# A change to a kernel

A Trainium2 kernel in Tile. Each change is traced through the code before it is run; then its result is given, and at the end why.

## The inputs

From the reference program:

~~~python
kernel_name = 'mk_recurrent_d1_jaxref_r4_6749d9'
~~~

The reference program's inputs, by name, type and shape:

~~~text
L0_attn_x: float32 [8, 512, 512]
L0_attn_Wq: float32 [512, 512]
L0_attn_bq: float32 [512]
L0_attn_Wk: float32 [512, 512]
L0_attn_bk: float32 [512]
L0_attn_Wv: float32 [512, 512]
L0_attn_bv: float32 [512]
L0_attn_Wo: float32 [512, 512]
L0_attn_bo: float32 [512]
L0_ffn_SU_ug: float32 [512]
L0_ffn_SU_dp: float32 [2048]
L0_ffn_Wscale_ug: float32 [4096]
L0_ffn_Wscale_dp: float32 [512]
L0_ffn_W_up: float32 [2048, 512]
L0_ffn_W_gate: float32 [2048, 512]
L0_ffn_W_down: float32 [512, 2048]
~~~

## The kernel

This version passes the check below.

~~~python
from contextlib import ExitStack, contextmanager
import concourse.bass as bass
import concourse.tile as tile
from concourse import mybir
from concourse.masks import make_identity
from concourse._compat import with_exitstack
F32 = mybir.dt.float32
AF = mybir.ActivationFunctionType
ALU = mybir.AluOpType
PSUM = bass.MemoryType.PSUM
DRAM = bass.MemoryType.DRAM
P1, P2, P7, P3, P4, P5, P6 = range(7)
@with_exitstack
def kernel_body(
    ctx: ExitStack,
    tc: tile.TileContext,
    x: bass.AP,
    wq_t: bass.AP,
    wk_t: bass.AP,
    wv_t: bass.AP,
    wo_t: bass.AP,
    wup_t: bass.AP,
    wgate_t: bass.AP,
    wdown_t: bass.AP,
    cols: bass.AP,
    bo: bass.AP,
    wscale_dp: bass.AP,
    out: bass.AP,
):
    nc = tc.nc
    P = 128
    B, L, D = x.shape
    FF = wup_t.shape[1]
    KD = D // P
    NT = L // P
    NF = FF // P
    NG = NF // 2
    NU = NG // 2
    H = L // 2
    EPS = 1e-5
    QSCALE = 32 ** -0.5
    const = ctx.enter_context(tc.tile_pool(name="const", bufs=1))
    xop = ctx.enter_context(tc.tile_pool(name="xop", bufs=1))
    xip = ctx.enter_context(tc.tile_pool(name="xip", bufs=1))
    hop = ctx.enter_context(tc.tile_pool(name="hop", bufs=2))
    wpool = ctx.enter_context(tc.tile_pool(name="wpool", bufs=4))
    xin = ctx.enter_context(tc.tile_pool(name="xin", bufs=1))
    t8 = ctx.enter_context(tc.tile_pool(name="t8", bufs=6))
    snap = ctx.enter_context(tc.tile_pool(name="snap", bufs=6))
    small = ctx.enter_context(tc.tile_pool(name="small", bufs=2))
    ps = ctx.enter_context(tc.tile_pool(name="ps", bufs=2, space=PSUM))
    dram = ctx.enter_context(tc.tile_pool(name="dram", bufs=1, space=DRAM))
    @contextmanager
    def background(behind=150):
        at = tc.cur_priority
        tc.cur_priority = at + behind
        yield
        tc.cur_priority = at
    cols_sb = const.tile([P, cols.shape[1]], F32, tag="cols", name="cols_sb")
    offs = {}
    at = 0
    for name, n in (
        ("bq", KD), ("bk", KD), ("bv", KD), ("su_ug", KD),
        ("su_dp", NF), ("w_up", NF), ("w_gate", NF),
    ):
        offs[name] = at
        at += n
    def col(name, i, n=1):
        return cols_sb[:, offs[name] + i : offs[name] + i + n]
    bo_r = const.tile([P, D], F32, tag="bo_r", name="bo_r")
    wsc_r = const.tile([P, P], F32, tag="wsc_r", name="wsc_r")
    ident = const.tile([P, P], F32, tag="ident", name="ident")
    had = const.tile([P, P], F32, tag="had", name="had")
    ones = const.tile([P, 1], F32, tag="ones", name="ones")
    su_ug = const.tile([P, KD], F32, tag="su_ug", name="su_ug")
    su_dp = const.tile([P, NF], F32, tag="su_dp", name="su_dp")
    def load_x(b, t=None, parts=1):
        if t is None:
            t = xin.tile([P, 3, 7, P], F32, tag="x", name=f"x_{b}")
            t = t.rearrange("p c s e -> p (c s e)")[:, : NT * D].rearrange("p (n d) -> p n d", n=NT)
        n = NT // parts
        for i in range(0, NT, n):
            nc.sync.dma_start(
                t[:, i : i + n], x[b, i * P : (i + n) * P, :].rearrange("(n p) d -> p n d", p=P)
            )
        return t
    def layernorm(b, xt, parts=1):
        n = NT // parts
        for i in range(0, NT, n):
            mv = small.tile([P, n, 2], F32, tag="mv", name=f"mv_{b}_{i}")
            for t in range(n):
                st = small.tile([P, 6], F32, tag="st", name=f"st_{b}_{i}_{t}")
                nc.vector.bn_stats(st, xt[:, i + t, :])
                nc.vector.bn_aggr(mv[:, t, :], st)
            rstd = small.tile([P, n], F32, tag="rstd", name=f"rstd_{b}_{i}")
            nc.vector.tensor_scalar(rstd, mv[:, :, 1], EPS, None, ALU.add)
            nc.scalar.activation(rstd, rstd, AF.Sqrt)
            nc.vector.reciprocal(rstd, rstd)
            for t in range(n):
                nc.vector.tensor_scalar(
                    xt[:, i + t, :], xt[:, i + t, :], mv[:, t, 0:1], rstd[:, t : t + 1],
                    ALU.subtract, ALU.mult,
                )
    def new_x(p, pool):
        return pool.tile([P, 7, 4, H], F32, tag="h" if pool is hop else "xo", name=f"xo_{p}")
    def new_inner(p):
        return xip.tile([P, 7, 3, H], F32, tag="xi", name=f"xi_{p}")
    def transposed(b, xt, xo):
        s = b % 2
        for t in range(NT):
            pt = ps.tile([P, KD, P], F32, tag="t", name=f"pt_{b}_{t}")
            for c in range(KD):
                nc.tensor.transpose(pt[:, c, :], xt[:, t, c * P : (c + 1) * P], ident)
            q = 2 * (t // 2)
            o = xo[:, :, q : q + 2, t % 2 * P : t % 2 * P + P]
            if s == 0:
                nc.scalar.copy(o[:, P1 : P2 + 1], pt.rearrange("p (h j) t -> p h j t", h=2))
            else:
                b12, b22 = pt[:, 0:2], pt[:, 2:4]
                nc.scalar.copy(o[:, P3], b22)
                nc.vector.tensor_tensor(o[:, P5], b12, o[:, P1], ALU.subtract)
                nc.vector.tensor_tensor(o[:, P6], b22, o[:, P5], ALU.subtract)
                nc.vector.tensor_tensor(o[:, P7], o[:, P3], b12, ALU.subtract)
        if s == 1:
            o = xo
            nc.vector.tensor_tensor(o[:, P4], o[:, P2], o[:, P6], ALU.subtract)
    def inner_tokens(xo, xi):
        nc.vector.tensor_tensor(xi[:, :, P5 - P4], xo[:, :, P7], xo[:, :, P1], ALU.subtract)
        nc.vector.tensor_tensor(xi[:, :, P6 - P4], xo[:, :, P3], xi[:, :, P5 - P4], ALU.subtract)
        nc.vector.tensor_tensor(xi[:, :, 0], xo[:, :, P2], xi[:, :, P6 - P4], ALU.subtract)
    def inner_t3(xo, factors):
        for i in factors:
            nc.vector.tensor_tensor(xo[:, i, P7], xo[:, i, P3], xo[:, i, P7], ALU.subtract)
    def inner_factor(xo, xi, i):
        return lambda k: xo[:, i, k] if k < P4 else xi[:, i, k - P4]
    def encode_tokens(eng, o):
        eng.tensor_tensor(o[..., P5, :], o[..., P7, :], o[..., P1, :], ALU.subtract)
        eng.tensor_tensor(o[..., P6, :], o[..., P3, :], o[..., P5, :], ALU.subtract)
        eng.tensor_tensor(o[..., P4, :], o[..., P2, :], o[..., P6, :], ALU.subtract)
        eng.tensor_tensor(o[..., P7, :], o[..., P3, :], o[..., P7, :], ALU.subtract)
    def encode_weights(eng, w):
        w = w.rearrange("p j s e -> p s j e") if len(w.shape) == 4 else w
        eng.tensor_tensor(w[:, P5], w[:, P7], w[:, P4], ALU.add)
        eng.tensor_tensor(w[:, P6], w[:, P5], w[:, P1], ALU.subtract)
        eng.tensor_tensor(w[:, P3], w[:, P2], w[:, P6], ALU.subtract)
        eng.tensor_tensor(w[:, P7], w[:, P1], w[:, P7], ALU.subtract)
    kept = {}
    inner = {}
    def new_w(name):
        return wpool.tile([P, 2, 7, P], F32, tag="w", name=f"w_{name}")
    def keep_w(name, w):
        d = dram.tile([P, 2 * 7 * P], F32, tag=f"d_{name}", name=f"d_{name}")
        nc.sync.dma_start(d, w.rearrange("p j s e -> p (j s e)"))
        kept[name] = d
        return w
    def stream_w(name):
        w = new_w("%s_%s" % (name[0], name[1] if type(name[1]) is int else "%d_%d" % name[1]))
        if name[0] == "gu":
            u, i = name[1]
            nc.sync.dma_start(w, inner[u][:, i])
        elif name[0] == "down":
            h, i = name[1]
            w = by_factor(w, 4)
            nc.sync.dma_start(w, wd[h][:, i])
        else:
            nc.sync.dma_start(flat(w), kept["%s_%d" % name])
            if name[0] == "o":
                w = by_factor(w)
        return w
    def raw_w(name, src, n0, dn, step, c0, dc):
        w = new_w(name)
        for a in range(2):
            tiles = src[:, c0 + a * dc : c0 + a * dc + P].rearrange("(n p) e -> p n e", p=P)
            for b in range(2):
                n = n0 + b * dn
                place = (P1, P2, P7, P4)[2 * a + b]
                nc.sync.dma_start(w[:, :, place, :], tiles[:, n : n + step + 1 : step])
        return w
    def flat(w):
        return w.rearrange("p j s e -> p (j s e)")
    def by_factor(w, n=1):
        w = flat(w) if len(w.shape) == 4 else w
        w = w[:, : 7 * n * 2 * P] if n == 1 else w[:, : n * 2 * P]
        return w.rearrange("p (s e) -> p s e", e=2 * P)
    def rows_w(w, src, n0, dn):
        for a in range(2):
            for b in range(2):
                n = n0 + b * dn
                nc.sync.dma_start(
                    w[:, (P1, P2, P7, P4)[2 * a + b]], src[n * P : (n + 1) * P, a * 2 * P : (a + 1) * 2 * P]
                )
    wd = [dram.tile([P, 7, 4, 2 * P], F32, tag=f"d_down_{h}", name=f"d_down_{h}") for h in range(2)]
    def down_w(u, j):
        t = t8.tile([P, 2, 7, P], F32, tag="t", name=f"wd_{u}_{j}")
        w = by_factor(t)
        rows_w(w, wd_f, u + NU * j, NG)
        def encode():
            encode_weights(nc.vector, w)
            nc.sync.dma_start(wd[u // 2][:, :, 2 * (u % 2) + j], w)
        at(8, encode)
    def inner_w(m, u, w0, w1):
        if u not in inner:
            inner[u] = dram.tile([P, 7, 2, 7, P], F32, tag=f"d_gu_{u}", name=f"d_gu_{u}")
        d = inner[u][:, :, ("gate", "up").index(m)]
        def store(c, t):
            nc.sync.dma_start(d[:, :, c, :], t)
        store(P1, w0[:, 0])
        store(P2, w0[:, 1])
        store(P4, w1[:, 1])
        t = xin.tile([P, 3, 7, P], F32, tag="x", name=f"s_{m}_{u}")
        nc.vector.tensor_tensor(t[:, 0], w1[:, 0], w1[:, 1], ALU.add)
        store(P5, t[:, 0])
        nc.vector.tensor_tensor(t[:, 1], t[:, 0], w0[:, 0], ALU.subtract)
        store(P6, t[:, 1])
        nc.vector.tensor_tensor(t[:, 2], w0[:, 1], t[:, 1], ALU.subtract)
        store(P3, t[:, 2])
        def s3():
            with background():
                nc.vector.tensor_tensor(t[:, 0], w0[:, 0], w1[:, 0], ALU.subtract)
                store(P7, t[:, 0])
        at(7, s3)
    agenda = []
    now = [0, 0]
    def at(place, fn):
        agenda.append((now[0] + place, now[1], fn))
        now[1] += 1
    def advance(n):
        end = now[0] + n
        while agenda and min(agenda)[0] < end:
            step = min(agenda, key=lambda e: e[:2])
            agenda.remove(step)
            now[0] = max(now[0], step[0])
            step[2]()
        now[0] = end
    def drain():
        advance(max([0] + [e[0] + 1 - now[0] for e in agenda]))
    def bank(tag, name, n):
        return ps.tile([P, n, L // n], F32, tag=tag, bufs={"px": 3, "py": 1, "pz": 2}[tag], name=f"{tag}_{name}")
    def group(name, ws, rhs, dst, then, bias=(None, None)):
        n = len(ws)
        u = n
        def product(p, i, first):
            for k in range(n):
                r = rhs(k, i)
                nc.tensor.matmul(
                    p.rearrange("p a t -> p (a t)") if len(r.shape) == 2 else p, ws[k][:, i, :], r,
                    start=(first and k == 0), stop=(k == n - 1), skip_group_check=True,
                )
        def snapshot(what, i):
            s = snap.tile([P, L], F32, tag="s", name=f"{what}_{name}")
            b = bias[min(i, 1)]
            p = px.rearrange("p a t -> p (a t)")
            if b is None:
                nc.scalar.copy(s, p)
            else:
                nc.scalar.activation(s, p, AF.Identity, bias=b)
            return s
        def output(i, s, p):
            nc.vector.tensor_tensor(dst[i], s, p.rearrange("p a t -> p (a t)"), ALU.add)
        px, py, pz = (bank(t, name, 2) for t in ("px", "py", "pz"))
        sums = {}
        def p1():
            product(px, P1, True)
            sums["a"] = snapshot("sa", 0)
        def p2():
            product(py, P2, True)
            output(0, sums["a"], py)
        def p6():
            product(px, P6, False)
            sums["b"] = snapshot("sb", 1)
        def p7():
            product(pz, P7, True)
        def p5():
            product(px, P5, False)
            sums["c"] = snapshot("sc", 2)
            output(2, sums["c"], pz)
        def p3():
            product(px, P3, False)
        def p4():
            product(pz, P4, False)
            output(1, sums["b"], pz)
            then(px.rearrange("p a t -> p (a t)"))
        at(0, p1)
        at(u, p2)
        at(3 * u, p6)
        at(5 * u, p7)
        at(6 * u, p5)
        at(9 * u, p3)
        at(11 * u, p4)
        advance(7 * u)
        between()
    def token_groups(name, n, tok, wts, dst, add=None, early=None, done=None):
        px, py, pz = {}, {}, {}
        sums, ws = {}, {}
        def product(p, i, g, first, ks=None):
            if i not in ws:
                ws[i] = wts(i)
            for k in ks or range(n):
                t = tok(k, i)
                for c in range(2):
                    nc.tensor.matmul(
                        p[:, c], t[:, (2 * g + c) * P : (2 * g + c + 1) * P], ws[i](k),
                        start=(first and k == 0 and c == 0), stop=(k == n - 1), skip_group_check=True,
                    )
        def read(what, o, a, s, g):
            if o is None:
                o = snap.tile([P, 2, 2 * P], F32, tag="s", name=f"{what}_{name}_{g}")
            if add is None:
                nc.scalar.copy(o, px[g])
            else:
                nc.vector.tensor_tensor(o, px[g], add(a, s, g), ALU.add)
            return o
        def output(o, p, a, s, g):
            nc.vector.tensor_tensor(dst(a, s, g), o, p, ALU.add)
            if done:
                done(a, s, g)
        def p1(g, ks=None):
            if g not in px:
                px[g] = bank("px", f"{name}_{g}", 2)
            product(px[g], P1, g, True, ks)
            if ks is None or n - 1 in ks:
                sums["a", g] = read("sa", None, 0, 0, g)
        def p7(g, ks=None):
            if g not in pz:
                pz[g] = bank("pz", f"{name}_{g}", 2)
            product(pz[g], P7, g, True, ks)
        def p2(g):
            py[g] = bank("py", f"{name}_{g}", 2)
            product(py[g], P2, g, True)
            output(sums["a", g], py[g], 0, 0, g)
        def p6(g):
            product(px[g], P6, g, False)
            sums["b", g] = read("sb", None, 1, 0, g)
        def p5(g):
            product(px[g], P5, g, False)
            s = read("sc", None, 1, 1, g)
            output(s, pz[g], 1, 1, g)
        def p3(g):
            product(px[g], P3, g, False)
            read("", dst(0, 1, g), 0, 1, g)
            if done:
                done(0, 1, g)
        def p4(g):
            product(pz[g], P4, g, False)
            output(sums["b", g], pz[g], 1, 0, g)
        steps = [(p, g) for p in (p1, p7) for g in range(2)]
        place = 0
        if early:
            a, b = range(early), range(early, n)
            for p, g in steps:
                at(place, lambda p=p, g=g: p(g, a))
                place += early
            place = max([place] + [e[0] - now[0] for e in agenda])
            for p, g in steps:
                at(place, lambda p=p, g=g: p(g, b))
                place += n - early
            steps = []
        steps += [(p2, 0), (p6, 0), (p2, 1), (p6, 1)]
        steps += [(p, g) for p in (p5, p3, p4) for g in range(2)]
        for p, g in steps:
            at(place, lambda p=p, g=g: p(g))
            place += n
        advance(place)
        between()
    def block_product(name, w, x, out, add, done):
        px, py, pz = (bank(t, name, 2) for t in ("px", "py", "pz"))
        sums = {}
        def product(p, i, first):
            for lane in range(2):
                nc.tensor.matmul(
                    p[:, lane], w[:, lane, i, :], x(i),
                    start=(first and lane == 0), stop=True, skip_group_check=True,
                )
        def read(what, m, q):
            s = snap.tile([P, 2, H], F32, tag="s", name=f"{what}_{name}")
            if add is None:
                nc.scalar.copy(s, px)
            else:
                nc.vector.tensor_tensor(s, px, add[:, m, :, q], ALU.add)
            return s
        def p1():
            product(px, P1, True)
            sums["a"] = read("sa", 0, 0)
        def p2():
            product(py, P2, True)
            nc.vector.tensor_tensor(out[:, 0, :, 0], sums["a"], py, ALU.add)
        def p7():
            product(pz, P7, True)
        def p6():
            product(px, P6, False)
            sums["b"] = read("sb", 1, 0)
        def p5():
            product(px, P5, False)
            sums["c"] = read("sc", 1, 1)
            nc.vector.tensor_tensor(out[:, 1, :, 1], sums["c"], pz, ALU.add)
        def p3():
            product(px, P3, False)
            if add is None:
                nc.scalar.copy(out[:, 0, :, 1], px)
            else:
                nc.vector.tensor_tensor(out[:, 0, :, 1], px, add[:, 0, :, 1], ALU.add)
        def p4():
            product(pz, P4, False)
            nc.vector.tensor_tensor(out[:, 1, :, 0], sums["b"], pz, ALU.add)
            if done:
                done()
        for place, fn in ((0, p1), (2, p2), (3, p7), (4, p6), (8, p5), (12, p3), (13, p4)):
            at(place, fn)
        advance(7)
    def x_rhs(xo):
        return lambda k, i: xo[:, i, k : k + 3 : 2, :]
    def attention(p, xo, get_w, behind):
        n = iter(range(6))
        co = hop.tile([P, 2, 7, L], F32, tag="h", name=f"co_{p}")
        def project(m, g, then):
            w = get_w(m, g)
            r = t8.tile([P, 2, 2, L], F32, tag="t", name=f"{m}_{p}_{g}")
            b = (col("b" + m, g), col("b" + m, g + 2))
            def whole(px):
                nc.scalar.activation(r[:, 0, 1], px, AF.Identity, bias=b[0])
                then(r)
            group(
                f"{m}_{p}_{g}", [w[:, 0], w[:, 1]], x_rhs(xo),
                (r[:, 0, 0], r[:, 1, 0], r[:, 1, 1]), whole, b,
            )
            behind.get(next(n), lambda: None)()
        def elu_plus_one(r, name):
            neg = t8.tile([P, 2, 2, L], F32, tag="t", name=f"neg_{name}")
            for h in range(2):
                nc.scalar.activation(neg[:, h], r[:, h], AF.Relu, scale=-1.0)
                nc.scalar.activation(neg[:, h], neg[:, h], AF.Exp, scale=-1.0)
                nc.vector.scalar_tensor_tensor(r[:, h], r[:, h], 1.0, neg[:, h], ALU.add, ALU.max)
        def heads(g):
            phi = {}
            def with_k(k):
                phi["k"] = k
                elu_plus_one(k, f"k_{p}_{g}")
            def with_v(v):
                k = phi["k"]
                for h in range(2):
                    nc.gpsimd.tensor_tensor(v[:, h], v[:, h], k[:, h], ALU.mult)
                    for s in range(2):
                        nc.vector.tensor_tensor_scan(
                            k[:, h, s], ones.to_broadcast([P, L]), v[:, h, s], 0.0, ALU.mult, ALU.add
                        )
            def with_q(q):
                k = phi["k"]
                elu_plus_one(q, f"q_{p}_{g}")
                for h in range(2):
                    nc.vector.scalar_tensor_tensor(
                        co[:, g, h : h + 3 : 2, :], k[:, h], QSCALE, q[:, h], ALU.mult, ALU.mult
                    )
                encode_tokens(nc.gpsimd, co[:, g])
            project("k", g, with_k)
            project("v", g, with_v)
            project("q", g, with_q)
        for g in range(2):
            heads(g)
        return co
    def put_by(name, t):
        d = dram.tile([P, NT * D], F32, tag=f"d_{name}", name=f"d_{name}")
        nc.sync.dma_start(d, t.rearrange("p n d -> p (n d)"))
        kept[name] = d
    def fetch(name):
        t = t8.tile([P, NT, D], F32, tag="t", name=name)
        nc.sync.dma_start(t.rearrange("p n d -> p (n d)"), kept[name])
        return t
    def block(t, a, g):
        return t[:, 2 * g : 2 * g + 2, a * 2 * P : (a + 1) * 2 * P]
    def project_out(p, co, get_w):
        ws = [get_w("o", k) for k in range(2)]
        r = [t8.tile([P, NT, D], F32, tag="t", name=f"o_{p}_{s}") for s in range(2)]
        def bias(a, s, g):
            return bo_r[:, a * 2 * P : (a + 1) * 2 * P].unsqueeze(1).to_broadcast([P, 2, 2 * P])
        token_groups(
            f"o_{p}", 2, lambda k, i: co[:, k, i, :], lambda i: lambda k: ws[k][:, i],
            lambda a, s, g: block(r[s], a, g), bias,
        )
        for s in range(2):
            put_by(f"s_{p}_{s}", r[s])
    def gate(p, f, xo, get_w):
        w = get_w("gate", f)
        g = t8.tile([P, 2, 2, L], F32, tag="t", name=f"g_{p}_{f}")
        def with_gate(px):
            nc.scalar.activation(g[:, 0, 0], g[:, 0, 0], AF.Silu, scale=col("w_gate", f))
            nc.scalar.activation(g[:, 0, 1], px, AF.Silu, scale=col("w_gate", f))
            nc.scalar.activation(g[:, 1], g[:, 1], AF.Silu, scale=col("w_gate", f + NG))
        group(
            f"gate_{p}_{f}", [w[:, 0], w[:, 1]], x_rhs(xo),
            (g[:, 0, 0], g[:, 1, 0], g[:, 1, 1]), with_gate,
        )
        return g
    def up(p, f, g, xo, ho, get_w):
        w = get_w("up", f)
        r = t8.tile([P, 2, 2, L], F32, tag="t", name=f"u_{p}_{f}")
        def with_up(px):
            nc.gpsimd.tensor_tensor(ho[:, P1], g[:, 0, 0], r[:, 0, 0], ALU.mult)
            nc.vector.tensor_tensor(ho[:, P7], g[:, 0, 1], px, ALU.mult)
            nc.gpsimd.tensor_tensor(ho[:, P2 : P3 + 1 : 2], g[:, 1], r[:, 1], ALU.mult)
            encode_tokens(nc.gpsimd, ho)
        group(
            f"up_{p}_{f}", [w[:, 0], w[:, 1]], x_rhs(xo),
            (r[:, 0, 0], r[:, 1, 0], r[:, 1, 1]), with_up,
        )
    def hidden_unit(p, u, x, ho, get_w, last):
        def new(name):
            return t8.tile([P, 2, 2, 2, H], F32, tag="t", name=f"{name}_{p}_{u}")
        def outer(i, out, add=None, done=None):
            w = get_w("gu", (u, i))
            block_product(f"gu_{p}_{u}_{i}", w, x(i), out, add, done)
        def whole(t, lane):
            return t[:, :, lane].rearrange("p m q t -> p m (q t)")
        def sub(eng, c, a, b):
            eng.tensor_tensor(ho[:, :, c], ho[:, :, a], ho[:, :, b], ALU.subtract)
        def gated(t, a, s, eng):
            g = whole(t, 0)
            for m in range(2):
                nc.scalar.activation(g[:, m], g[:, m], AF.Silu, scale=col("w_gate", u + m * NU + a * NG))
            eng.tensor_tensor(ho[:, :, (P1, P7, P2, P3)[2 * a + s]], g, whole(t, 1), ALU.mult)
        eng = nc.vector if last else nc.gpsimd
        ra, rv, ru1 = new("a"), new("v"), new("u1")
        rest = {}
        def with_u1():
            rest["u3"] = r = new("u3")
            for m in range(2):
                nc.gpsimd.tensor_tensor(r[:, m], ru1[:, m], rv[:, m], ALU.add)
        def with_r():
            for m in range(2):
                nc.gpsimd.tensor_tensor(rv[:, m], rv[:, m], rr[:, m], ALU.add)
            gated(rv, 1, 1, nc.gpsimd)
        def with_c12():
            gated(rest["u3"], 0, 1, eng)
            sub(eng, P5, P7, P1)
            sub(eng, P6, P3, P5)
            sub(eng, P7, P3, P7)
        def with_c21():
            gated(ru1, 1, 0, eng)
            sub(eng, P4, P2, P6)
        outer(P1, ra)
        outer(P5, rv)
        outer(P6, ru1, ra, with_u1)
        outer(P2, ra, ra, lambda: gated(ra, 0, 0, nc.gpsimd))
        rr = new("r")
        outer(P7, rr, ru1, with_r)
        while "u3" not in rest:
            advance(1)
        outer(P3, rest["u3"], rest["u3"], with_c12)
        outer(P4, ru1, rr, with_c21)
    def down(p, half, hos, get_w, ds=None, ss=None, ys=None):
        if half == 0:
            ds = [t8.tile([P, NT, D], F32, tag="t", name=f"dn_{p}_{s}") for s in range(2)]
        parts = {}
        def gated(a, s, g):
            d, r, y = (block(t[s], a, g) for t in (ds, ss, ys))
            nc.scalar.activation(d, d, AF.Silu)
            last = p == B // 2 - 1 and (a, s) == (1, 0)
            (nc.vector if last else nc.gpsimd).tensor_tensor(r, r, d, ALU.mult)
            nc.vector.tensor_tensor(y, y, r, ALU.add)
            parts[s, g] = parts.get((s, g), 0) + 1
            if parts[s, g] == 2:
                nc.sync.dma_start(
                    out[2 * p + s, 2 * g * P : (2 * g + 2) * P].rearrange("(n p) d -> p n d", p=P),
                    ys[s][:, 2 * g : 2 * g + 2],
                )
        def wts(i):
            w = get_w("down", (half, i))
            return lambda k: w[:, k]
        def at_ds(a, s, g):
            return block(ds[s], a, g)
        token_groups(
            f"dn_{p}_{half}", 4, lambda k, i: hos[k // 2][:, k % 2, i, :], wts, at_ds,
            at_ds if half else None, 3 if p == 0 else 2, gated if half else None,
        )
        if half == 0:
            for s in range(2):
                put_by(f"d_{p}_{s}", ds[s])
    def load_y(p, s):
        y = t8.tile([P, NT, D], F32, tag="t", name=f"y_{p}_{s}")
        nc.sync.dma_start(y, x[2 * p + s].rearrange("(n p) d -> p n d", p=P))
        return y
    def butterfly(eng, dst, src, h):
        s = src.rearrange("p (a t h) e -> p a t h e", t=2, h=h)
        d = dst.rearrange("p (a t h) e -> p a t h e", t=2, h=h)
        eng.tensor_tensor(d[:, :, 0], s[:, :, 0], s[:, :, 1], ALU.add)
        eng.tensor_tensor(d[:, :, 1], s[:, :, 0], s[:, :, 1], ALU.subtract)
    def folded_w(name, src, f):
        w = raw_w(f"{name}_{f}", src, 0, 2, 1, f * P, NG * P)
        places = (slice(P1, P7 + 1, 2), slice(P2, P4 + 1, 3))
        rs = []
        def butterflies():
            t = t8.tile([P, 2, 2, 2, 2, P], F32, tag="t", name=f"r_{name}_{f}")
            r2, r = t[:, 0], t[:, 1]
            rs.append(r)
            a, b = (w[:, :, place, :] for place in places)
            nc.vector.tensor_tensor(r2[:, 0], a, b, ALU.add)
            nc.vector.tensor_tensor(r2[:, 1], a, b, ALU.subtract)
            nc.vector.tensor_tensor(r[:, :, 0], r2[:, :, 0], r2[:, :, 1], ALU.add)
            nc.vector.tensor_tensor(r[:, :, 1], r2[:, :, 0], r2[:, :, 1], ALU.subtract)
        def fold():
            for b in range(2):
                p = ps.tile([P, 2, 2, P], F32, tag="t", name=f"pw_{name}_{f}_{b}")
                tc.keep_in_program_order(
                    nc.tensor.matmul(
                        p.rearrange("p j a e -> p (j a e)"), had,
                        rs[0][:, b].rearrange("p j a e -> p (j a e)"), start=True, stop=True,
                    )
                )
                for j in range(2):
                    nc.scalar.activation(
                        w[:, j, places[b], :], p[:, j], AF.Copy, scale=su_ug[:, 2 * b + j : 2 * b + j + 1]
                    )
            encode_weights(nc.vector, w)
            folded[name, f] = w
            if f >= NU:
                with background():
                    inner_w(name, f - NU, folded[name, f - NU], w)
        return w, [(10, butterflies), (5, fold)]
    folded = {}
    wd_f = dram.tile([FF, D], F32, tag="wd_f", name="wd_f")
    def down_tiles(rs):
        n = NF * P
        r = [rs[:, i * n : (i + 1) * n].rearrange("p (c e) -> p c e", c=NF) for i in range(2)]
        return r + [rs[:, 2 * n : 2 * n + n // 2].rearrange("p (c e) -> p c e", c=NF)]
    def load_down(o, rs):
        r = rs[o % 2]
        nc.sync.dma_start(r, wdown_t[:, o * P : (o + 1) * P].rearrange("(c p) e -> p c e", p=P))
        nc.sync.dma_start(wsc_r, wscale_dp[o * P : (o + 1) * P].partition_broadcast(P))
    def butterflies_down(o, rs):
        r, r2 = rs[o % 2], rs[2]
        nc.vector.tensor_tensor(r, r, wsc_r.unsqueeze(1).to_broadcast([P, NF, P]), ALU.mult)
        for e in range(2):
            half = r[:, :, e * P // 2 : (e + 1) * P // 2]
            butterfly(nc.vector, r2, half, 8)
            butterfly(nc.vector, half, r2, 4)
            butterfly(nc.vector, r2, half, 2)
            butterfly(nc.vector, half, r2, 1)
        return r
    def fold_down(o, r):
        for a in range(NF // 4):
            p = ps.tile([P, 4, P], F32, tag="t", name=f"pwd_{o}_{a}")
            tc.keep_in_program_order(
                nc.tensor.matmul(
                    p.rearrange("p c e -> p (c e)"), had,
                    r[:, 4 * a : 4 * a + 4].rearrange("p c e -> p (c e)"), start=True, stop=True,
                )
            )
            for c in range(4):
                nc.scalar.activation(
                    r[:, 4 * a + c], p[:, c], AF.Copy, scale=su_dp[:, 4 * a + c : 4 * a + c + 1]
                )
        nc.sync.dma_start(wd_f[:, o * P : (o + 1) * P].rearrange("(c p) e -> p c e", p=P), r)
    sources = {"q": wq_t, "k": wk_t, "v": wv_t}
    def first_w(m, g):
        if m == "gate":
            return folded_w(m, wgate_t, g)
        if m == "up":
            return folded_w(m, wup_t, g)
        name, eng = f"{m}_{g}", nc.gpsimd
        if m == "o":
            t = new_w(name)
            w = by_factor(t)
            rows_w(w, wo_t, g, 2)
        else:
            t = w = raw_w(name, sources[m], 0, 2, 1, g * P, 2 * P)
        def encode():
            encode_weights(eng, w)
            keep_w(name, t)
        return w, [(5, encode)]
    def later_w(m, g):
        return stream_w((m, g)), []
    queue = []
    def list_attention(first, p, between=()):
        keys = [(m, g) for g in range(2) for m in ("k", "v", "q")]
        queue.extend((first, *key) for key in keys[:1] + list(between) + keys[1:])
    def list_ffn(first, out_first, out):
        o = [(out_first, "o", g) for g in range(2)] if out else []
        for u in range(NU):
            if first:
                keys = [(True, m, f) for m in ("gate", "up") for f in (u, u + NU)]
                keys[2:2] = o
            else:
                keys = [(False, "gu", (u, i)) for i in (P1, P5, P6, P2, P7, P3, P4)] + o
            o = []
            queue.extend(keys)
            if u % 2:
                queue.extend((False, "down", (u // 2, i)) for i in (P1, P7, P2, P6, P5, P3, P4))
    list_attention(True, 0)
    list_attention(False, 1, [("o", 0), ("o", 1)])
    queue[7:9] = [(True, "o", 0), (True, "o", 1)]
    list_ffn(True, False, True)
    list_ffn(False, False, False)
    for p in range(2, B // 2):
        list_attention(False, p)
        list_ffn(False, False, True)
    ahead = []
    def ask(n):
        while queue and len(ahead) < n:
            first, m, g = queue.pop(0)
            w, steps = (first_w if first else later_w)(m, g)
            ahead.append({"key": (m, g), "w": w, "steps": steps, "traced": 0, "asked": 0, "place": 0})
    def step_of(e):
        def step():
            if e["traced"] < len(e["steps"]):
                e["traced"] += 1
                e["steps"][e["traced"] - 1][1]()
        return step
    def get_w(m, g):
        ask(3)
        e = ahead.pop(0)
        w = e["w"]
        assert e["key"] == (m, g), (e["key"], m, g)
        for _ in e["steps"]:
            step_of(e)()
        for i, e in enumerate(ahead):
            left = i > 0 and e["key"][0] != "o"
            while e["asked"] < len(e["steps"]) - left:
                e["place"] = max(now[0] + e["steps"][e["asked"]][0], e["place"] + 4)
                at(e["place"] - now[0], step_of(e))
                e["asked"] += 1
        return w
    xs = [load_x(b, t8.tile([P, NT, D], F32, tag="t", name=f"x_{b}"), parts=2) for b in range(2)]
    nc.scalar.dma_start(cols_sb, cols)
    nc.scalar.dma_start(bo_r, bo.partition_broadcast(P))
    make_identity(nc, ident)
    had2 = t8.tile([P, P], F32, tag="t", name="had2")
    src = ident
    for i in range(7):
        dst = had if i % 2 == 0 else had2
        s = src.rearrange("p (a t h) -> p a t h", t=2, h=1 << i)
        d = dst.rearrange("p (a t h) -> p a t h", t=2, h=1 << i)
        nc.gpsimd.tensor_tensor(d[:, :, 0, :], s[:, :, 0, :], s[:, :, 1, :], ALU.add)
        nc.gpsimd.tensor_tensor(d[:, :, 1, :], s[:, :, 0, :], s[:, :, 1, :], ALU.subtract)
        src = dst
    x0 = new_x(0, hop)
    for b in range(2):
        layernorm(b, xs[b], parts=2)
        transposed(b, xs[b], x0)
    nc.vector.memset(ones, 1.0)
    nc.vector.tensor_scalar(su_ug, col("su_ug", 0, KD), D ** -0.5, None, ALU.mult)
    nc.vector.scalar_tensor_tensor(
        su_dp, col("su_dp", 0, NF), FF ** -0.5, col("w_up", 0, NF), ALU.mult, ALU.mult
    )
    rs = down_tiles(xip.tile([P, 7 * 3 * H], F32, tag="xi", name="rd"))
    rd = {}
    groups = [0]
    plan = {}
    for o, (n, a, b) in enumerate(((0, 1, 3), (3, 5, 7), (6, 8, 10), (9, 11, 13))):
        plan.setdefault(n, []).append(lambda o=o: load_down(o, rs))
        plan.setdefault(a, []).append(lambda o=o: rd.update({o: butterflies_down(o, rs)}))
        plan.setdefault(b, []).append(lambda o=o: fold_down(o, rd[o]))
    for n, u, j in ((14, 0, 0), (15, 0, 1), (15, 1, 0), (16, 1, 1), (22, 2, 0), (23, 2, 1), (24, 3, 0), (25, 3, 1)):
        plan.setdefault(n, []).append(lambda u=u, j=j: down_w(u, j))
    def between():
        for step in plan.pop(groups[0], []):
            with background():
                step()
        groups[0] += 1
    def tokens(b, xo):
        t = load_x(b)
        layernorm(b, t)
        transposed(b, t, xo)
    def ffn(p, xo, xi, first, co, after):
        hos = []
        for u in range(NU):
            if first:
                gs = [gate(p, f, xo, get_w) for f in (u, u + NU)]
                if u == 0 and co is not None:
                    project_out(p, co, get_w)
                ho = hop.tile([P, 2, 7, L], F32, tag="h", name=f"ho_{p}_{u}")
                for m in range(2):
                    up(p, u + m * NU, gs[m], xo, ho[:, m], get_w)
            else:
                ho = hop.tile([P, 2, 7, L], F32, tag="h", name=f"ho_{p}_{u}")
                hidden_unit(p, u, lambda i: inner_factor(xo, xi, i), ho, get_w, u % 2 == 1)
                if u == 0 and co is not None:
                    project_out(p, co, get_w)
            hos.append(ho)
            if u == 1:
                down(p, 0, hos, get_w)
                hos = []
            after.get(u, lambda: None)()
        ds, ss = [], []
        for s in range(2):
            ds.append(fetch(f"d_{p}_{s}"))
            ss.append(fetch(f"s_{p}_{s}"))
        ys = [load_y(p, s) for s in range(2)]
        down(p, 1, hos, get_w, ds, ss, ys)
        drain()
    held = {}
    def load_next(p):
        held["x"] = [load_x(2 * p + s) for s in range(2)]
        for s in range(2):
            layernorm(2 * p + s, held["x"][s])
    def transpose_next(p):
        held["xo"] = new_x(p, xop)
        for s in range(2):
            transposed(2 * p + s, held["x"][s], held["xo"])
    d_x0 = dram.tile([P, 7 * 4 * H], F32, tag="d_x0", name="d_x0")
    def put_x0():
        nc.sync.dma_start(d_x0, x0.rearrange("p i k t -> p (i k t)"))
    def fetch_x0():
        held["xo"] = xo = new_x(0, xop)
        nc.sync.dma_start(xo.rearrange("p i k t -> p (i k t)"), d_x0)
        held["xi"] = xi = new_inner(0)
        with background():
            inner_tokens(xo, xi)
            inner_t3(xo, range(7))
    x1 = new_x(1, xop)
    def next_tokens(b):
        with background(40):
            tokens(b, x1)
    co0 = attention(0, x0, get_w, {0: lambda: next_tokens(2), 1: put_x0, 2: lambda: next_tokens(3)})
    co1 = attention(1, x1, get_w, {0: lambda: project_out(0, co0, get_w)})
    ffn(1, x1, None, True, co1, {3: fetch_x0})
    ffn(0, held["xo"], held["xi"], False, None, {2: lambda: load_next(2), 3: lambda: transpose_next(2)})
    for p in range(2, B // 2):
        xo, xi = held["xo"], new_inner(p)
        with background():
            inner_tokens(xo, xi)
        co = attention(p, xo, get_w, {})
        inner_t3(xo, (P1, P5, P6, P2, P7))
        at(9, lambda: inner_t3(xo, (P3, P4)))
        more = p + 1 < B // 2
        ffn(
            p, xo, xi, False, co,
            {2: lambda: load_next(p + 1), 3: lambda: transpose_next(p + 1)} if more else {},
        )
_OUT = (8, 512, 512)
def kernel(**inputs):
    import numpy as np
    import concourse.bacc as bacc
    from concourse.bass_utils import run_bass_kernel_spmd
    a = {k[3:]: np.asarray(v) for k, v in inputs.items()}
    def columns(v):
        return v.reshape(-1, 128).T
    laid = {
        "x": a["attn_x"],
        "wq_t": a["attn_Wq"].T,
        "wk_t": a["attn_Wk"].T,
        "wv_t": a["attn_Wv"].T,
        "wo_t": a["attn_Wo"].T,
        "wup_t": a["ffn_W_up"].T,
        "wgate_t": a["ffn_W_gate"].T,
        "wdown_t": a["ffn_W_down"].T,
        "cols": np.concatenate(
            [
                columns(a[n])
                for n in (
                    "attn_bq", "attn_bk", "attn_bv", "ffn_SU_ug", "ffn_SU_dp", "ffn_Wscale_ug",
                )
            ],
            axis=1,
        ),
        "bo": a["attn_bo"],
        "wscale_dp": a["ffn_Wscale_dp"],
    }
    nc = bacc.Bacc("TRN2", target_bir_lowering=False, num_devices=1)
    arrays, args = {}, []
    for name, v in laid.items():
        v = np.ascontiguousarray(v)
        arrays[f"in_{name}_dram"] = v
        args.append(
            nc.dram_tensor(f"in_{name}_dram", v.shape, mybir.dt.from_np(v.dtype), kind="ExternalInput").ap()
        )
    args.append(nc.dram_tensor("out_0_dram", _OUT, F32, kind="ExternalOutput").ap())
    with tile.TileContext(nc) as tc:
        kernel_body(tc, *args)
    r = run_bass_kernel_spmd(nc, [arrays], core_ids=[0])
    return r.results[0]["out_0_dram"]
~~~

## The check

Each version is built for the chip and then run in the instruction-level simulator with its race detector on. The run must end, and the outputs must be finite and agree with the reference within bounds. A version can fail by a data race, a semaphore race, a deadlock, NaN or inf, wrong values, a read of memory that it has not written, or a refusal by the build. The simulator fills memory that was never written with NaN and refuses most reads of bytes that still belong to an earlier tile. Tile gives a tile its slot at its first write; tiles of one tag take their slots in the order in which the code first writes them, while other ready work may be reordered; a deadlock over slots is found when the kernel is built.

## Change 1, to the kernel above

~~~diff
--- before.py
+++ after.py
@@ -236,7 +236,7 @@
         advance(max([0] + [e[0] + 1 - now[0] for e in agenda]))
     def bank(tag, name, n):
         return ps.tile([P, n, L // n], F32, tag=tag, bufs={"px": 3, "py": 1, "pz": 2}[tag], name=f"{tag}_{name}")
-    def group(name, ws, rhs, dst, then, bias=(None, None)):
+    def group(name, ws, rhs, dst, at_x, then, bias=(None, None)):
         n = len(ws)
         u = n
         def product(p, i, first):
@@ -276,17 +276,18 @@
             output(2, sums["c"], pz)
         def p3():
             product(px, P3, False)
+            at_x(px.rearrange("p a t -> p (a t)"))
         def p4():
             product(pz, P4, False)
             output(1, sums["b"], pz)
-            then(px.rearrange("p a t -> p (a t)"))
+            then()
         at(0, p1)
         at(u, p2)
         at(3 * u, p6)
         at(5 * u, p7)
         at(6 * u, p5)
-        at(9 * u, p3)
-        at(11 * u, p4)
+        at(11 * u, p3)
+        at(16 * u, p4)
         advance(7 * u)
         between()
     def token_groups(name, n, tok, wts, dst, add=None, early=None, done=None):
@@ -418,10 +419,9 @@
             b = (col("b" + m, g), col("b" + m, g + 2))
             def whole(px):
                 nc.scalar.activation(r[:, 0, 1], px, AF.Identity, bias=b[0])
-                then(r)
             group(
                 f"{m}_{p}_{g}", [w[:, 0], w[:, 1]], x_rhs(xo),
-                (r[:, 0, 0], r[:, 1, 0], r[:, 1, 1]), whole, b,
+                (r[:, 0, 0], r[:, 1, 0], r[:, 1, 1]), whole, lambda: then(r), b,
             )
             behind.get(next(n), lambda: None)()
         def elu_plus_one(r, name):
@@ -481,26 +481,28 @@
     def gate(p, f, xo, get_w):
         w = get_w("gate", f)
         g = t8.tile([P, 2, 2, L], F32, tag="t", name=f"g_{p}_{f}")
-        def with_gate(px):
+        def at_x(px):
+            nc.scalar.activation(g[:, 0, 1], px, AF.Silu, scale=col("w_gate", f))
+        def with_gate():
             nc.scalar.activation(g[:, 0, 0], g[:, 0, 0], AF.Silu, scale=col("w_gate", f))
-            nc.scalar.activation(g[:, 0, 1], px, AF.Silu, scale=col("w_gate", f))
             nc.scalar.activation(g[:, 1], g[:, 1], AF.Silu, scale=col("w_gate", f + NG))
         group(
             f"gate_{p}_{f}", [w[:, 0], w[:, 1]], x_rhs(xo),
-            (g[:, 0, 0], g[:, 1, 0], g[:, 1, 1]), with_gate,
+            (g[:, 0, 0], g[:, 1, 0], g[:, 1, 1]), at_x, with_gate,
         )
         return g
     def up(p, f, g, xo, ho, get_w):
         w = get_w("up", f)
         r = t8.tile([P, 2, 2, L], F32, tag="t", name=f"u_{p}_{f}")
-        def with_up(px):
+        def at_x(px):
+            nc.vector.tensor_tensor(ho[:, P7], g[:, 0, 1], px, ALU.mult)
+        def with_up():
             nc.gpsimd.tensor_tensor(ho[:, P1], g[:, 0, 0], r[:, 0, 0], ALU.mult)
-            nc.vector.tensor_tensor(ho[:, P7], g[:, 0, 1], px, ALU.mult)
             nc.gpsimd.tensor_tensor(ho[:, P2 : P3 + 1 : 2], g[:, 1], r[:, 1], ALU.mult)
             encode_tokens(nc.gpsimd, ho)
         group(
             f"up_{p}_{f}", [w[:, 0], w[:, 1]], x_rhs(xo),
-            (r[:, 0, 0], r[:, 1, 0], r[:, 1, 1]), with_up,
+            (r[:, 0, 0], r[:, 1, 0], r[:, 1, 1]), at_x, with_up,
         )
     def hidden_unit(p, u, x, ho, get_w, last):
         def new(name):
@@ -614,7 +616,7 @@
             if f >= NU:
                 with background():
                     inner_w(name, f - NU, folded[name, f - NU], w)
-        return w, [(10, butterflies), (5, fold)]
+        return w, [(12, butterflies), (6, fold)]
     folded = {}
     wd_f = dram.tile([FF, D], F32, tag="wd_f", name="wd_f")
     def down_tiles(rs):
@@ -744,11 +746,11 @@
     rd = {}
     groups = [0]
     plan = {}
-    for o, (n, a, b) in enumerate(((0, 1, 3), (3, 5, 7), (6, 8, 10), (9, 11, 13))):
+    for o, (n, a, b) in enumerate(((1, 4, 6), (4, 7, 9), (7, 10, 12), (10, 13, 15))):
         plan.setdefault(n, []).append(lambda o=o: load_down(o, rs))
         plan.setdefault(a, []).append(lambda o=o: rd.update({o: butterflies_down(o, rs)}))
         plan.setdefault(b, []).append(lambda o=o: fold_down(o, rd[o]))
-    for n, u, j in ((14, 0, 0), (15, 0, 1), (15, 1, 0), (16, 1, 1), (22, 2, 0), (23, 2, 1), (24, 3, 0), (25, 3, 1)):
+    for n, u, j in ((16, 0, 0), (16, 0, 1), (17, 1, 0), (18, 1, 1), (22, 2, 0), (23, 2, 1), (24, 3, 0), (25, 3, 1)):
         plan.setdefault(n, []).append(lambda u=u, j=j: down_w(u, j))
     def between():
         for step in plan.pop(groups[0], []):
@@ -800,16 +802,20 @@
         nc.sync.dma_start(d_x0, x0.rearrange("p i k t -> p (i k t)"))
     def fetch_x0():
         held["xo"] = xo = new_x(0, xop)
-        nc.sync.dma_start(xo.rearrange("p i k t -> p (i k t)"), d_x0)
         held["xi"] = xi = new_inner(0)
-        with background():
-            inner_tokens(xo, xi)
-            inner_t3(xo, range(7))
+        d = d_x0.rearrange("p (i k t) -> p i k t", i=7, k=4)
+        def piece(i):
+            nc.sync.dma_start(xo[:, i], d[:, i])
+            with background():
+                inner_tokens(xo[:, i : i + 1], xi[:, i : i + 1])
+                inner_t3(xo, (i,))
+        for n, i in enumerate((P1, P5, P6, P2, P7, P3, P4)):
+            at(6 * n, lambda i=i: piece(i))
     x1 = new_x(1, xop)
     def next_tokens(b):
         with background(40):
             tokens(b, x1)
-    co0 = attention(0, x0, get_w, {0: lambda: next_tokens(2), 1: put_x0, 2: lambda: next_tokens(3)})
+    co0 = attention(0, x0, get_w, {0: lambda: next_tokens(2), 2: lambda: next_tokens(3), 4: put_x0})
     co1 = attention(1, x1, get_w, {0: lambda: project_out(0, co0, get_w)})
     ffn(1, x1, None, True, co1, {3: fetch_x0})
     ffn(0, held["xo"], held["xi"], False, None, {2: lambda: load_next(2), 3: lambda: transpose_next(2)})
~~~

### Trace

1. Hunks in order.
- `group` takes `at_x` plus a `then()` without an argument. p3 calls `at_x(px)`, and p4 calls `then()`. Places change from 9u/11u to 11u/16u (PSUM tags px, pz).
- `project`, `gate` and `up` move the px read into the p3 step (t8 tiles r and g, hop tile ho).
- `folded_w` delays go from (10, 5) to (12, 6).
- `plan` for `load_down`, `butterflies_down`, `fold_down` and `down_w` is shifted (rs, wsc_r, wd_f, wd).
- `fetch_x0` loads seven pieces at places 0, 6, ..., 36 (xo, xi).
- `put_x0` goes from key 1 to key 4.

2. Group timetable with n = u = 2: p1 0, p2 2, p6 6, p7 10, p5 12, p3 22, p4 32, and `advance(14)`. Can px run out at its 3 slots? First writes fall at 0, 14, 28, 42, and the first px has its last access at 22, before 42. For pz (2 slots) the first writes fall at 10, 24, 38, and the first pz ends at 32, before 38. Both close within a run of groups. Each bank tile is 2*256*4 = 2048 bytes, one bank, and each product of `group` covers the whole tile, so there no accumulation group shares a bank with another.

3. Is `at_x` reading the right sum? px collects P1, P6, P5, P3, and p3 is its last product. Formerly the read came in p4, which does not touch px. In `gate`, g[:, 0, 1] is written by at_x only. g[:, 0, 0] and g[:, 1] are activated in `with_gate`, after `output(1, ...)`. In `up`, ho[:, P7] is written at 22 and `encode_tokens` reads it at 32. The vector op has one PSUM input (px) and g from SBUF, which is legal. `up` reads g[:, 0, 1]; its gate group began at least 28 earlier, so its at_x (place 22) is traced first.

4. Within a head: k starts 0 (then at 32), v starts 14 (46), q starts 28 (60). `phi["k"]` is set at 32, before 46, and `with_q` comes at 60. No KeyError.

5. Who reads co, and when? co[:, g] is written in `with_q` by `co[:, g, h : h + 3 : 2, :]` and `encode_tokens`. Take attention(0) starting at time 0. Six groups advance 14 each: k0 0, v0 14, q0 28, k1 42, v1 56, q1 70, end 84. `with_q` for g=1 is traced at 70 + 32 = 102. With the old place 22 it was 92.

6. attention(1) begins at 84 with k_1_0, whose `advance(14)` gives end 98. The loop test `min(agenda)[0] < end` runs only items below 98, so q1's p4 at 102 stays queued. Then `behind` key 0 calls `project_out(0, co0, get_w)` at now = 98. `between()` calls no `advance`, and neither does `get_w`, so nothing moves the clock further.

7. `project_out` calls `token_groups` with n=2 and early=None. Its steps are p1(0) at 98, p1(1) at 100, p7(0) at 102, p7(1) at 104, p2(0) at 106. p1(0) runs `product(px[0], P1, 0, True, None)` over k = 0, 1 with `co[:, k, i, :]`. For k=1 that is co[:, 1, P1, :]. Is it written by then? The only writer is the `with_q` of step 5, at 102. The matmuls at 98 and 100 are therefore traced before their operand's write.

8. Could dependency tracking repair it? Dependencies follow traced order, so the later write is made to wait for these reads (write after read) and nothing makes the read wait for data. At 102 the old p4 has the lower index and goes before p7(0), so p7 onwards is sound. Only the P1 products for both g are exposed, on every schedule.

9. What do the bytes hold? co0 is the second tile of tag "h" in hop (bufs=2). x0 holds the first slot, and co0 gets the other at its first write, `with_q` for g=0 at 60. That write covers only co[:, 0]. No earlier "h" tile used this slot, so co[:, 1, P1] was never written and contains the NaN fill. No earlier tile used the slot, so no stale-owner question arises.

10. Other readers of co: co1 is read in ffn(1) after two gate groups, at 112 + 28 = 140 relative to its attention, past 130. For p >= 2 a `hidden_unit` of seven `advance(7)` comes first. Both are fine.

11. Down after first-pass up groups: early=2 uses hos[0], long finished. The remaining steps are placed at `max([place] + ...)`, after the pending p4 at 18. Fine.

12. Can token groups starve on pz? p7(1) is traced at +6 while the previous group's p4 sits at +18. In the old version p4 sat at +8, also after +6, so the release already lay behind that first write. That p4 needs no new pz tile and can be scheduled ahead. The internals of `keep_in_program_order` are not shown, so no deadlock is claimed.

13. `plan`: at 4, butterflies(0) is appended before load(1), so wsc_r is read before it is overwritten. At 7, butterflies(1) precedes load(2) into rs[0], whose fold ran at 6. At 10, load(3) into rs[1] follows fold(1) at 9. fold(3) at 15 precedes `down_w` at 16. The last `down_w` of the first half is at 18 plus 8 places, ahead of the down prefetch near group 20.

14. `fetch_x0`: each piece writes xo[:, i] before that piece's inner ops. The `advance` of the last `down` in ffn(1) runs all seven. `inner_tokens` on one factor touches that factor alone. `put_x0` at key 4 stores x0, which is only read there, long before the fetch.

15. Weighing: the certain fault is the P1 product of `project_out(0, ...)`, reading co0[:, 1, P1] at 98 and 100 before its write at 102. It comes early and needs no race. NaN would spread from it, but the first event is expected to be the read of never-written memory; a report as NaN is the nearest alternative.

Verdict before the run: it reads memory that it has not written, or goes out of bounds (chance of passing: 4 in 100).

### Result

The version read memory that it had not written, or went out of bounds.

~~~text
RuntimeError: Attempt to read data for sbuf tensor co_0_245 (id: 36) accessed memory that's uninitialized
~~~

## Trying a fix

Step 7 found it. The message's `co_0` (its suffix `_245` and id 36 are build labels) is co0: `at(16 * u, p4)` puts q1's `with_q` at 102, behind P1 products at 98 and 100. `14 * u` gives 98, ahead by index. Sibling slip: `at(9, ...)` subtracts in xo's P4 factor before q1's `p4`.

~~~diff
--- before.py
+++ after.py
@@ -288,5 +288,5 @@
         at(6 * u, p5)
         at(11 * u, p3)
-        at(16 * u, p4)
+        at(14 * u, p4)
         advance(7 * u)
         between()
@@ -826,5 +826,5 @@
         co = attention(p, xo, get_w, {})
         inner_t3(xo, (P1, P5, P6, P2, P7))
-        at(9, lambda: inner_t3(xo, (P3, P4)))
+        at(15, lambda: inner_t3(xo, (P3, P4)))
         more = p + 1 < B // 2
         ffn(
~~~

At the tie on 98, q1's `p4` has the lower index, so co0 is written before the P1 products. For p of 2 and up, q1 started at T runs `p4` at T + 28, and the subtraction now follows at T + 29, long before the hidden unit's P3 product at T + 49. The PSUM and t8 lifetimes in the trace shrink slightly. A different schedule could still meet a slot deadlock, which weighs little. Chance of passing: 87 in 100.

The patched version passed the check.

The pass confirms that co0's reads now find written data and that the run ends with values within bounds; the patched version was not run on a chip. It cures the fault by moving the write ahead in emission. It gives up 2 of the 5 units of `u` by which the change delayed p4, in every group. The order at 98 rests on a tie broken by index; calling `project_out` one group later, with the queue adjusted, would leave a margin. The `at(15, ...)` hunk was not tested alone, so it is not proven.

## Why change 1 failed

The rule comes from the code: a step's instructions are emitted when `advance` reaches its place, and a read emitted before its operand's write gets no dependency on that write. The passing kernel had the same call on key 0, protected by 92 < 98.

The second fault follows the mirrored rule: an overwrite emitted before an old value's last reader makes that reader wait for the overwrite, and it then takes the new value. Before the change, p4 at +8 after the last q group lay ahead of the overwrite at +9.

A chip would be harmed by the first fault too: the matmuls would take leftover SBUF contents.

The trace in hindsight. The forecast before the run was right. Steps 5 to 7 decided it: 98 and 100 against 102.

The result settles step 9: the checker stops at the uninitialized read. It also settles the doubt about pz in step 12: a deadlock over slots is found when the kernel is built, and this version was built and reached the simulator.

The trace missed a second fault. For p >= 2, `at(9, lambda: inner_t3(xo, (P3, P4)))` rewrites `xo[:, i, P7]` for factor P4 at +9 after the last q group. In the failing version that group's P4 product, which reads the same block, came at 32 - 14 = +18 (formerly +8). Wrong values would follow; no run showed them, because the first fault stopped the run. In the patched version the product is at 28 - 14 = +14 and the overwrite at +15. The P3 product, at 22 - 14 = +8 (+4 before the change), was ahead of +9 all along.

To carry over. When a change moves the steps of a software agenda that emits instructions, recompute for every tile written or overwritten by a step, or by a call outside the agenda, whether each write is still emitted before its first reader and each overwrite after its last.
